# A change to a kernel

A Trainium2 kernel in raw Bass. Each change is traced through the code before it is run; then its result is given, and at the end why.

## The inputs

The reference program's inputs, by name, type and shape:

~~~text
L0_attn_x: float32 [4, 1024, 128]
L0_attn_qkv_w: float32 [384, 128]
L0_attn_proj_w: float32 [128, 128]
L0_attn_proj_b: float32 [128]
L0_attn_slopes: float32 [16]
L0_ffn_gate: float32 [8, 128]
L0_ffn_corr_bias: float32 [8]
L0_ffn_w1: float32 [8, 64, 64]
L0_ffn_w2: float32 [8, 64, 64]
L0_ffn_fc1_w: float32 [64, 128]
L0_ffn_fc2_w: float32 [128, 64]
L0_ffn_up_w: float32 [512, 128]
L0_ffn_down_w: float32 [128, 512]
~~~

## The kernel

This version passes the check below. Parts that the changes do not touch are left out, as marked.

~~~python
from contextlib import ExitStack
import numpy as np
import concourse.bass as bass
from concourse import mybir
F32 = mybir.dt.float32
BF16 = mybir.dt.bfloat16
ALU = mybir.AluOpType
ACT = mybir.ActivationFunctionType
AX = mybir.AxisListType
P = 128
BATCH, SEQ, DIM = 4, 1024, 128
HEADS = 16
HD = DIM // HEADS
HALF = HD // 2
EXPERTS, LATENT, INTER, SHARED = 8, 64, 64, 512
GROUPS = 2
PER_GROUP = EXPERTS // GROUPS
HIDDEN = SHARED + EXPERTS * INTER
HT = HIDDEN // P
ST = SHARED // P
CHUNK = 512
TILES = CHUNK // P
CHUNKS = BATCH * SEQ // CHUNK
HALVES = SEQ // CHUNK
GH = 4
HG = HEADS // GH
NGRP = BATCH * HG
KT = SEQ // P
PARTS = 3
VW = HD + 1
EPS = 1e-5
SCALE = HD ** -0.5
QK_ROWS = PARTS * PARTS * HD
SHIFT_ROW = QK_ROWS
PLAIN_K = SHIFT_ROW + PARTS
BIAS_ROW = 96
BIAS_ROWS = PARTS + KT * PARTS + PARTS
FULL_K = BIAS_ROW + BIAS_ROWS
SHIFT_LIMIT = 32.0
SLOTS = 3
PSTEPS = 4
FILL_FROM = 8
UNITS = KT * GH
ROUTE_STEPS = 15
class Chunk:
    def __init__(self, pair, k):
        self.pair, self.k = pair, k
        self.n = 2 * pair + k
        self.batch = pair + k // 2
        self.half = k % 2
        self.seen = self.batch + 1
        self.loads_ahead = not (isinstance(self.n, int) and self.n + 2 >= CHUNKS)
        self.at_least = self.n if isinstance(pair, int) else 2 + k
    def next(self, by=1):
        return Chunk(self.pair, self.k + by)
# ... lines 56 to 65 left out
def shape_constants():
# ... lines 67 to 73 left out
    block, r = pos // P, pos % P
# ... lines 75 to 84 left out
    for row in range(BIAS_ROWS):
        last = row >= BIAS_ROWS - PARTS
# ... lines 87 to 96 left out
def program(nc, io, consts, out):
    ctx = ExitStack()
    with ctx:
        def sb(name, shape, dt=F32):
            return ctx.enter_context(nc.sbuf_tensor(name, shape, dt))
        def sem(name):
            return ctx.enter_context(nc.semaphore(name))
        x1_dram = nc.dram_tensor("x1_scratch", [BATCH * SEQ, DIM], F32)
        part_dram = [nc.dram_tensor(f"{n}_parts", [PARTS, BATCH * DIM, SEQ], BF16) for n in "qk"]
        shift_dram = nc.dram_tensor("shift_parts", [PARTS, BATCH * HEADS, SEQ], BF16)
        v_dram = nc.dram_tensor("v_scratch", [NGRP, P, KT, GH * VW], F32)
        o_dram = nc.dram_tensor("o_scratch", [BATCH * HEADS, VW, SEQ], F32)
        x_tiles = io["L0_attn_x"].rearrange("b (h t p) c -> (b h) p t c", p=P, t=TILES)
        x1_tiles = x1_dram[:, :].rearrange("(n t p) c -> n p t c", p=P, t=TILES)
# ... lines 111 to 113 left out
        shift_group = shift_dram[:, :, :].rearrange("a (g j) t -> g a j t", j=GH)
        shift_heads = shift_dram[:, :, :].rearrange("a (b h) t -> a h b t", b=BATCH)
        shift_rows = shift_dram[:, :, :].rearrange("a (g j) (q r) -> g (j q) a r", j=GH, r=P)
        v_chunk = v_dram[:, :, :, :].rearrange("(b g) p (h k) c -> b h p g (k c)", b=BATCH, h=HALVES)
# ... lines 118 to 125 stand in the diff
        earlier = sb("earlier", [P, EXPERTS, EXPERTS])
        corr = sb("corr", [P, EXPERTS])
        proj_bias = sb("proj_bias", [P, DIM])
        w_in = sb("w_in", [P, HIDDEN])
        w_out = sb("w_out", [P, HT, DIM])
        gate_t = sb("gate_t", [P, P])
        qkv_t = sb("qkv_t", [P, 3, DIM])
        rot_t = sb("rot_t", [P, 2, DIM])
        proj_t = sb("proj_t", [P, DIM])
        headsum = sb("headsum", [P, HEADS], BF16)
        norm_max = sb("norm_max", [HEADS, 2, CHUNKS])
        bound_ok = sb("bound_ok", [1, 1], mybir.dt.int32)
        head_scale = sb("head_scale", [P, BATCH * HEADS, 3])
# ... lines 139 to 146 stand in the diff
            raw_up = tmp("raw_up", [P, ST, DIM])
            raw_w1 = tmp("raw_w1", [P, 4, LATENT])
# ... lines 149 to 154 left out
            raw_proj = tmp("raw_proj", [P, DIM])
# ... lines 156 to 165 left out
            bank = [own.enter_context(nc.psum_tensor(f"prep{i}", [P, CHUNK], F32)) for i in range(8)]
            prep_mm, prep_cp, prep_v = sem("prep_mm"), sem("prep_cp"), sem("prep_v")
            slopes = io["L0_attn_slopes"].rearrange("(a h) -> a h", a=1)
            br = slice(BIAS_ROW, FULL_K)
            loads = [
# ... lines 171 to 175 left out
                (raw_fc2[:, :], io["L0_ffn_fc2_w"]),
                (raw_down[:, :], io["L0_ffn_down_w"]),
# ... lines 178 to 183 stand in the diff
                (slope8[:, :].rearrange("p (b h) -> p b h", b=BATCH), slopes.unsqueeze(1).broadcast_to([P, BATCH, HEADS])),
                (diag[:, :, :], consts["diag"]),
                (headsum_f32[:, :], consts["headsum"]),
                (bias_f32[br, :, :], consts["biasrows"]),
                (bias_sel[br, :], consts["biassel"]),
            ]
            @block.sync
# ... lines 191 to 196 stand in the diff
                tr = nc.tensor.transpose
                for t in range(4):
                    tr(bank[0][:, t * P:(t + 1) * P], raw_up[:, t, :], ident[:, :])
                    tr(bank[1][0:LATENT, t * P:(t + 1) * P], raw_w1[:, t, :], ident[:, :])
                    tr(bank[2][:, t * P:(t + 1) * P], raw_down[:, t * P:(t + 1) * P], ident[:, :])
                tr(bank[3][0:LATENT, 0:P], raw_fc2[:, :], ident[:, :])
                tr(bank[3][:, P:P + EXPERTS], raw_gate[:, :], ident[0:EXPERTS, 0:EXPERTS])
                tr(bank[3][:, 2 * P:3 * P], raw_proj[:, :], ident[:, :])
                for s in range(3):
                    last = tr(bank[4][:, s * P:(s + 1) * P], raw_qkv[:, s, :], ident[:, :])
                last.then_inc(prep_mm, 1)
                pe.wait_ge(prep_cp, 1)
                nc.tensor.matmul(bank[5][:, :], raw_fc1[:, :], w1_t[:, :], start=True, stop=True)
                for t in range(4):
                    last = nc.tensor.matmul(bank[6][:, t * P:(t + 1) * P],
                                            raw_w2[:, 2 * t:2 * t + 2, :].rearrange("l e i -> l (e i)"),
                                            fc2_t[:, :], start=True, stop=True)
                last.then_inc(prep_mm, 1)
            @block.vector
            def _(dve):
                v = nc.vector
# ... lines 218 to 233 stand in the diff
                dve.wait_ge(prep_v, 1)
                v.tensor_copy(part_hi[:, :], slope8[:, :]).then_inc(prep_v, 1)
# ... lines 236 to 242 left out
                v.tensor_copy(head_scale[:, :, 0], slope8[:, :]).then_inc(prep_v, 1)
                dve.wait_ge(prep_v, 6)
                done = 6
                for side in range(2):
# ... lines 247 to 249 left out
                    for i, part in enumerate((part_mid, part_low)):
                        done += 1
                        dve.wait_ge(prep_v, done)
                        dst = (rest1, head_scale[:, :, 1 + side])[i]
                        src = (rest2, rest1)[i]
# ... lines 255 to 268 left out
def token_pass(nc, sem, number, env):
    first = number == 1
    ident, earlier, corr = env["ident"], env["earlier"], env["corr"]
    w_in, w_out, gate_t = env["w_in"], env["w_out"], env["gate_t"]
    headsum = env["headsum"]
    qkv_t, rot_t, proj_t, proj_bias = env["qkv_t"], env["rot_t"], env["proj_t"], env["proj_bias"]
    RT = HT - ST
    with ExitStack() as own:
        def sb(name, shape, dt=F32):
            return own.enter_context(nc.sbuf_tensor(f"p{number}_{name}", shape, dt))
        def ps(name, shape):
            return own.enter_context(nc.psum_tensor(f"p{number}_{name}", shape, F32))
        def s(name):
            return sem(f"p{number}_{name}")
# ... lines 283 to 319 left out
        x_loaded = [s("x_loaded0"), s("x_loaded1")]
        half_set = s("half_set")
        rstd_ready = [s("rstd_ready"), s("rstd2_ready")]
        norm_step, norm_ready, turned, xt_ready = s("norm_step"), s("norm_ready"), s("turned"), s("xt_ready")
# ... lines 324 to 327 left out
        sq_pool, sq_act = s("squared_by_pool"), s("squared_by_act")
        ffn_made, res_ready, res_stored = s("ffn_made"), s("res_ready"), s("res_stored")
# ... lines 330 to 375 stand in the diff
                sp.wait_ge(v_ready, c.n + 1)
                for g in range(HG):
                    sp.dma_start(env["v_chunk"][c.batch, c.half][:, g], v_ext[:, g].rearrange("p t c -> p (t c)")
                                 ).then_inc(v_stored, 16)
                for side in range(2):
                    sp.wait_ge(parts_ready[side], c.n + 1)
                    sp.dma_start(env["part_chunk"][side][c.batch, c.half], parts[:, side]
# ... lines 383 to 401 stand in the diff
                    load(c.next(2))
                if first and c.at_least >= 1:
                    store_qkv(c.next(-1))
                sp.wait_ge(res_ready, c.n + 1)
                sp.dma_start((env["x1_tiles"] if first else env["out_tiles"])[c.n], res[:, :, :]
                             ).then_inc(res_stored, 16)
# ... lines 408 to 418 left out
        def _(pe):
# ... lines 420 to 493 left out
            def norms(c):
                pe.wait_ge(squares_ready, c.n + 1)
                pe.wait_ge(v_ready, c.n + 1)
                pe.wait_ge(turn_ready, 4 * c.n + 4)
                for side in range(2):
                    last = nc.tensor.matmul(ps_q[0:HEADS, side, :], headsum[:, :], squares[:, side, :],
# ... lines 500 to 506 stand in the diff
                gate(Chunk(0, 0))
                turn_gate(Chunk(0, 0))
            def body(c, end):
# ... lines 510 to 537 left out
        def _(act):
            def copy(dst, src):
                return nc.scalar.activation(dst, src, ACT.Copy)
# ... lines 541 to 620 left out
            def lead():
                take_xt(Chunk(0, 0))
                take_logits(Chunk(0, 0))
                exp_logits(Chunk(0, 0))
            def tail(c):
# ... lines 626 to 631 stand in the diff
        def _(pool):
            def power(c, which, step):
                pool.wait_ge(step, 4 * c.n + 4)
                nc.gpsimd.tensor_tensor(rstd[:, which, :], veps[:, which, :], minus_half[:, :],
                                        ALU.pow).then_inc(rstd_ready[which], 1)
            def square(c, m):
# ... lines 638 to 640 left out
                nc.gpsimd.tensor_tensor(hid[:, m, :], relu[:, m, :], relu[:, m, :], ALU.mult).then_inc(sq_pool, 1)
            def k_side(c):
                pool.wait_ge(turn_ready, 4 * c.n + 4)
                nc.gpsimd.tensor_tensor(roped[:, 1, :], turn_a[:, 1, :], turn_b[:, 1, :], ALU.add).then_inc(k_sum, 1)
# ... lines 645 to 650 left out
            def square_qk(c):
                pool.wait_ge(rope_step, 4 * c.n + 1)
                pool.wait_ge(k_sum, c.n + 1)
                if c.at_least >= 1:
                    pool.wait_ge(norms_made, c.n)
                nc.gpsimd.tensor_tensor(squares[:, :, :], roped[:, :, :], roped[:, :, :],
                                        ALU.mult).then_inc(squares_ready, 1)
# ... lines 658 to 675 left out
                        power(c.next(2), 0, norm_step)
                    power(c, 1, norm2_step)
# ... lines 678 to 684 stand in the diff
            v = nc.vector
            def moments(src, which, step, n):
# ... lines 687 to 689 left out
                last.then_inc(step, 1)
                dve.wait_ge(step, at + 1)
# ... lines 692 to 694 left out
                v.tensor_tensor(var_n[:, which, :], stats[:, which, :, 2], stats[:, which, :, 5],
                                ALU.add).then_inc(step, 1)
                dve.wait_ge(step, at + 2)
                v.tensor_scalar(mean[:, which, :], mean2[:, which, :], 0.5, None, ALU.mult)
                v.tensor_tensor(apart2[:, which, :], apart[:, which, :], apart[:, which, :], ALU.mult)
                v.tensor_scalar(var_in[:, which, :], var_n[:, which, :], 1.0 / DIM, EPS, ALU.mult,
                                ALU.add).then_inc(step, 1)
                dve.wait_ge(step, at + 3)
                v.scalar_tensor_tensor(out=veps[:, which, :], in0=apart2[:, which, :], scalar=0.25,
                                       in1=var_in[:, which, :], op0=ALU.mult, op1=ALU.add).then_inc(step, 1)
            def centre(src, dst, which, n, t):
                if t == 0:
                    dve.wait_ge(rstd_ready[which], n + 1)
# ... lines 708 to 714 stand in the diff
                v.tensor_tensor(o_norm[:, :], o_in[:, c.half, :], rden[:, c.half, :], ALU.mult).then_inc(o_ready, 1)
                v.tensor_tensor(x_biased[:, :, :], x_in[:, c.half],
                                proj_bias[:, :].unsqueeze(1).broadcast_to([P, TILES, DIM]),
# ... lines 718 to 726 left out
            def norm(c):
# ... lines 728 to 731 left out
                src = x_ln[:, c.half] if first else x[:, c.half]
# ... lines 733 to 799 left out
            def scale(c, m):
# ... lines 801 to 816 left out
            def rotary(c):
# ... lines 818 to 832 left out
                v.tensor_copy(parts[:, 0, 0, :], roped[:, 0, :]).then_inc(rope_step, 1)
                dve.wait_ge(rope_step, 4 * c.n + 2)
                v.tensor_tensor(left[:, 0, :], roped[:, 0, :], parts[:, 0, 0, :], ALU.subtract).then_inc(rope_step, 1)
                dve.wait_ge(rope_step, 4 * c.n + 3)
                v.tensor_copy(parts[:, 0, 1, :], left[:, 0, :]).then_inc(rope_step, 1)
                dve.wait_ge(rope_step, 4 * c.n + 4)
                v.tensor_tensor(parts[:, 0, 2, :], left[:, 0, :], parts[:, 0, 1, :],
                                ALU.subtract).then_inc(parts_ready[0], 1)
            def largest_norms(c):
                dve.wait_ge(norms_made, c.n + 1)
# ... lines 843 to 852 stand in the diff
                if first:
# ... lines 854 to 859 stand in the diff
            def body(c, end):
                if not first and not end:
# ... lines 862 to 879 left out
            def tail(c):
                if first:
                    largest_norms(c.next(-1))
                    for t in range(TILES):
                        norm2(c, t)
# ... lines 885 to 890 stand in the diff
            at = HD * (PARTS * a + b)
# ... lines 892 to 911 stand in the diff
        product = sb("product", [HEADS, BATCH])
        both = sb("both", [HEADS, 2, BATCH])
        bound = sb("bound", [HEADS, BATCH])
        half = sb("half", [HEADS, BATCH])
        within = sb("within", [HEADS, BATCH])
        all_within = sb("all_within", [HEADS, 1])
        minus = sb("minus", [HEADS, BATCH])
# ... lines 919 to 928 stand in the diff
        def _(pool):
            nc.gpsimd.memset(half[:, :], 0.5).then_inc(half_set, 1)
            pool.wait_ge(half_set, 1)
            pool.wait_ge(step, 2)
            nc.gpsimd.tensor_tensor(bound[:, :], product[:, :], half[:, :], ALU.pow).then_inc(rooted, 1)
        @block.tensor
        def _(pe):
            pe.wait_ge(judged, 1)
            nc.tensor.transpose(ps[0:1, 0:HEADS], all_within[:, :], ident[0:HEADS, 0:HEADS]).then_inc(turned, 1)
# ... lines 938 to 944 stand in the diff
            v.tensor_tensor(product[:, :], both[:, 0, :], both[:, 1, :], ALU.mult).then_inc(step, 1)
            dve.wait_ge(rooted, 1)
            v.tensor_scalar(within[:, :], bound[:, :], SHIFT_LIMIT, None, ALU.is_le).then_inc(step, 1)
            dve.wait_ge(step, 3)
            v.tensor_reduce(all_within[:, :], within[:, :], AX.X, ALU.min).then_inc(judged, 1)
            v.tensor_scalar(minus[:, :], bound[:, :], -1.0, None, ALU.mult).then_inc(step, 1)
            dve.wait_ge(step, 4)
            v.tensor_copy(hi[:, :], minus[:, :]).then_inc(step, 1)
            dve.wait_ge(step, 5)
            v.tensor_copy(part[:, 0, :], hi[:, :])
            v.tensor_tensor(left[:, :], minus[:, :], hi[:, :], ALU.subtract).then_inc(step, 1)
            dve.wait_ge(step, 6)
            v.tensor_copy(mid[:, :], left[:, :]).then_inc(step, 1)
            dve.wait_ge(step, 7)
            v.tensor_copy(part[:, 1, :], mid[:, :])
            v.tensor_tensor(part[:, 2, :], left[:, :], mid[:, :], ALU.subtract).then_inc(step, 1)
            dve.wait_ge(step, 8)
            for a in range(PARTS):
                for b in range(BATCH):
                    last = v.tensor_scalar(shift[:, a, b, :], zeros[:, :], part[:, a, b:b + 1], None, ALU.add)
# ... lines 965 to 976 stand in the diff
        def sb(name, shape, dt=F32):
# ... lines 978 to 984 stand in the diff
        rest = sb("rest", [UNITS, P])
# ... lines 986 to 999 stand in the diff
                    load_parts(sp, env, g + 1, q_op, k_op, loaded)
                    sp.wait_ge(shift_ready, g + 1)
                    sp.dma_start(env["shift_rows"][g], shift[:, :, :]).then_inc(shift_stored, 16)
# ... lines 1003 to 1012 stand in the diff
                with pe.Fori(0, NGRP) as g:
                    pe.wait_ge(loaded, 16 * PART_LOADS * (g + 1))
                    pe.wait_ge(bias_set, g + 1)
                    for j in range(GH):
                        for qt in range(KT):
                            u = KT * j + qt
                            pe.wait_ge(reduced, UNITS * g + u + 1)
                            for lo, hi, behind in pieces(qt * P):
                                rows = FULL_K if behind else PLAIN_K
                                last = nc.tensor.matmul(scores[:, u % 2, lo:hi], q_op[0:rows, j, qt * P:(qt + 1) * P],
                                                        k_op[0:rows, j, lo:hi], start=True, stop=True)
                            last.then_inc(scores_made, 1)
                    pe.wait_ge(reduced, UNITS * (g + 1) + 2)
                    nc.tensor.transpose(ps_t[0:UNITS, 0:P], largest[:, :], ident[:, :]).then_inc(turned, 1)
        @block.vector
# ... lines 1028 to 1039 stand in the diff
                            u = KT * j + qt
                            dve.wait_ge(scores_made, UNITS * g + u + 1)
                            block_at = scores[:, u % 2, qt * P:(qt + 1) * P]
                            v.scalar_tensor_tensor(out=block_at, in0=diag[:, 1, :],
                                                   scalar=now[:, par, j, 0:1], in1=block_at,
                                                   op0=ALU.mult, op1=ALU.add).then_inc(diag_added, 1)
# ... lines 1046 to 1049 left out
                    dve.wait_ge(turned, g + 1)
                    v.tensor_scalar(largest_t[:, :], ps_t[0:UNITS, 0:P], -1.0, None, ALU.mult).then_inc(part_step, 1)
# ... lines 1052 to 1060 left out
                    v.tensor_tensor(shift[:, 2, :], rest[:, :], shift[:, 1, :], ALU.subtract).then_inc(shift_ready, 1)
# ... lines 1062 to 1067 left out
def attention(nc, sem, env):
    diag, head_scale = env["diag"], env["head_scale"]
    with ExitStack() as own:
        def sb(name, shape, dt=F32):
# ... lines 1072 to 1087 stand in the diff
        o_ready, o_stored = s("o_ready"), s("o_stored")
        block = own.enter_context(nc.Block())
        def in_groups(eng, body):
            body(0, 0, 0, False)
            with eng.Fori(0, NGRP // 2 - 1) as pair:
                body(2 * pair + 1, 1, pair, False)
                body(2 * pair + 2, 0, pair + 1, False)
# ... lines 1095 to 1113 stand in the diff
                    sp.wait_ge(scores_made, UNITS * (g + 1))
                    load(g + 2, par)
# ... lines 1116 to 1137 stand in the diff
                    rows = PLAIN_K if ahead else FULL_K
                    last = nc.tensor.matmul(scores[:, u % SLOTS, lo:hi], k_op[par][0:rows, j, kt * P:(kt + 1) * P],
                                            q_op[par][0:rows, j, lo:hi], start=True, stop=True)
                last.then_inc(scores_made, 1)
            def weigh(g, par, seen, kt, half):
                if half == 0:
                    pe.wait_ge(slots_free, SLOTS + UNITS * g + GH * (kt + 1))
                    if kt == 0:
                        pe.wait_ge(v_loaded[par], 16 * (seen + 1))
                if kt == 0:
                    pe.wait_ge(o_ready, 2 * g + 1 + half)
# ... lines 1149 to 1171 left out
        def _(dve):
            v = nc.vector
            def take_scales(g, par):
                v.tensor_copy(now[:, par], head_scale[:, bass.ds(GH * g, GH), :]).then_inc(now_set, 1)
            def read_acc(g):
                dve.wait_ge(steps_free, KT * (g + 1) + PSTEPS)
                dve.wait_ge(o_stored, 16 * GH * g + 1)
                v.tensor_copy(o_out[:, 0:CHUNK], acc[:, 0:CHUNK]).then_inc(o_ready, 1)
                v.tensor_copy(o_out[:, CHUNK:SEQ], acc[:, CHUNK:SEQ]).then_inc(o_ready, 1)
            def body(g, par, seen, end):
                for u in range(UNITS):
                    kt, j = divmod(u, GH)
                    if u == GH + 2 and (not isinstance(g, int) or g > 0):
                        read_acc(g - 1)
                    dve.wait_ge(scores_made, UNITS * g + u + 1)
                    block_at = scores[:, u % SLOTS, kt * P:(kt + 1) * P]
                    v.scalar_tensor_tensor(out=block_at, in0=diag[:, 0, :], scalar=now[:, par, j, 0:1],
# ... lines 1189 to 1206 stand in the diff
        def _(act):
            with act.Fori(0, NGRP) as g:
                for u in range(UNITS):
                    kt, j = divmod(u, GH)
                    if j == 0:
                        act.wait_ge(steps_free, KT * g + kt + 1)
                    act.wait_ge(diag_added, UNITS * g + u + 1)
                    nc.scalar.activation(weights[:, kt % PSTEPS, j, :], scores[:, u % SLOTS, :],
                                         ACT.Exp).then_inc(slots_free, 1)
# ... lines 1216 to 1218 left out
def kernel(**inputs):
# ... lines 1220 to 1222 left out
    arrays, io, consts = {}, {}, {}
    for name in _INS:
        a = np.ascontiguousarray(inputs[name])
        arrays[f"in_{name}_dram"] = a
        io[name] = nc.dram_tensor(f"in_{name}_dram", a.shape, mybir.dt.from_np(a.dtype), kind="ExternalInput").ap()
    for name, a in shape_constants().items():
        arrays[f"const_{name}"] = a
        consts[name] = nc.dram_tensor(f"const_{name}", a.shape, mybir.dt.from_np(a.dtype), kind="ExternalInput").ap()
# ... lines 1231 to 1234 left out
~~~

## The check

Each version is built for the chip and then run in the instruction-level simulator with its race detector on. The run must end, and the outputs must be finite and agree with the reference within bounds. A version can fail by a data race, a semaphore race, a deadlock, NaN or inf, wrong values, a read of memory that it has not written, or a refusal by the build. The simulator fills memory that was never written with NaN and refuses most reads of bytes that still belong to an earlier tile.

## Change 1, to the kernel above

~~~diff
--- before.py
+++ after.py
@@ -118,8 +118,8 @@
         v_group = v_dram[:, :, :, :]
         o_group = o_dram[:, :, :].rearrange("(g j) r t -> g j r t", j=GH)
         rden_dram = nc.dram_tensor("rden_scratch", [BATCH * HEADS, SEQ], F32)
-        den_half = o_dram[:, :, :].rearrange("n r (h t) -> h n r t", h=HALVES)[:, :, HD, :]
-        rden_half = rden_dram[:, :].rearrange("n (h t) -> h n t", h=HALVES)
+        den_batch = o_dram[:, :, :].rearrange("(b j) r (e t) -> b j e r t", b=BATCH, t=P)[:, :, :, HD, :]
+        rden_batch = rden_dram[:, :].rearrange("(b j) (e t) -> b j e t", b=BATCH, t=P)
         rden_chunk = rden_dram[:, :].rearrange("(b j) (h t) -> b h j t", b=BATCH, h=HALVES)
         o_chunk = o_dram[:, :, :].rearrange("(b j) r (h t) -> b h j r t", b=BATCH, h=HALVES)
         ident = sb("ident", [P, P])
@@ -139,8 +139,23 @@
         diag = sb("diag", [P, 2, P])
         bias_rows = sb("bias_rows", [P, 2, SEQ], BF16)
         bias_sel = sb("bias_sel", [P, 8])
+        x_ln = sb("x_ln", [P, 2, TILES, DIM])
+        rope = sb("rope", [P, 4, SEQ])
+        q_op = [sb(f"q_op{i}", [P, GH, SEQ], BF16) for i in range(2)]
+        k_op = [sb(f"k_op{i}", [P, GH, SEQ], BF16) for i in range(2)]
+        zeros = sb("zeros", [HEADS, SEQ], BF16)
+        x_in = sb("x_in", [P, 2, TILES, DIM])
+        o_in = sb("o_in", [P, 2, CHUNK])
+        rden = sb("rden", [P, 2, CHUNK])
+        den_all = sb("den_all", [P, BATCH, P])
+        den_rec = sb("den_rec", [P, BATCH, P])
+        ln_loaded, rope_loaded = [sem("ln_loaded0"), sem("ln_loaded1")], sem("rope_loaded")
+        qk_loaded = [sem("qk_loaded0"), sem("qk_loaded1")]
+        in_loaded = [sem("in_loaded0"), sem("in_loaded1")]
+        den_loaded, den_turned, den_stored = sem("den_loaded"), sem("den_turned"), sem("den_stored")
+        shift_stored = sem("shift_stored")
         w_ready = sem("w_ready")
-        c_loaded = sem("c_loaded")
+        c_loaded, t_loaded = sem("c_loaded"), sem("t_loaded")
         with nc.Block() as block, ExitStack() as own:
             def tmp(name, shape, dt=F32):
                 return own.enter_context(nc.sbuf_tensor(name, shape, dt))
@@ -178,6 +193,8 @@
                 (raw_gate[:, :], io["L0_ffn_gate"]),
                 (raw_qkv[:, :, :], io["L0_attn_qkv_w"].rearrange("(s p) c -> p s c", p=P)),
                 (raw_proj[:, :], io["L0_attn_proj_w"]),
+            ]
+            table_loads = [
                 (earlier[:, :, :], consts["earlier"].rearrange("p (a b) -> p a b", a=EXPERTS)),
                 (corr[:, :], io["L0_ffn_corr_bias"].rearrange("(a h) -> a h", a=1).broadcast_to([P, EXPERTS])),
                 (proj_bias[:, :], io["L0_attn_proj_b"].rearrange("(a h) -> a h", a=1).broadcast_to([P, DIM])),
@@ -191,6 +208,26 @@
             def _(sp):
                 for dst, src in loads:
                     sp.dma_start(dst, src).then_inc(c_loaded, 16)
+                for dst, src in table_loads:
+                    sp.dma_start(dst, src).then_inc(t_loaded, 16)
+                for n in range(2):
+                    sp.dma_start(x_ln[:, n], x_tiles[n]).then_inc(ln_loaded[n], 16)
+                sp.dma_start(rope[:, :, :], consts["rope"]).then_inc(rope_loaded, 16)
+            @block.gpsimd
+            def _(pool):
+                for i in range(2):
+                    nc.gpsimd.memset(q_op[i][64:BIAS_ROW], 0.0)
+                    nc.gpsimd.memset(k_op[i][64:BIAS_ROW], 1.0)
+                nc.gpsimd.memset(zeros[:, :], 0.0)
+            @block.scalar
+            def _(act):
+                act.wait_ge(prep_mm, 1)
+                def copy(dst, src):
+                    return nc.scalar.activation(dst, src, ACT.Copy)
+                copy(w_in[:, 0:SHARED], bank[0][:, :])
+                copy(w_out[:, 0:ST, :], bank[2][:, :].rearrange("p (t n) -> p t n", n=DIM))
+                copy(proj_t[:, :], bank[3][:, 2 * P:3 * P])
+                copy(qkv_t[:, :, :], bank[4][:, 0:3 * P].rearrange("p (s n) -> p s n", n=DIM)).then_inc(w_ready, 1)
             @block.tensor
             def _(pe):
                 pe.wait_ge(c_loaded, 16 * len(loads))
@@ -218,16 +255,13 @@
                 dve.wait_ge(prep_mm, 1)
                 v.tensor_copy(w1_t[:, :], bank[1][0:LATENT, :])
                 v.tensor_copy(fc2_t[:, :], bank[3][0:LATENT, 0:P]).then_inc(prep_cp, 1)
-                v.tensor_copy(w_in[:, 0:SHARED], bank[0][:, :])
-                v.tensor_copy(w_out[:, 0:ST, :], bank[2][:, :].rearrange("p (t n) -> p t n", n=DIM))
                 v.memset(gate_t[:, EXPERTS:P], 0.0)
                 v.tensor_copy(gate_t[:, 0:EXPERTS], bank[3][:, P:P + EXPERTS])
-                v.tensor_copy(proj_t[:, :], bank[3][:, 2 * P:3 * P])
-                v.tensor_copy(qkv_t[:, :, :], bank[4][:, 0:3 * P].rearrange("p (s n) -> p s n", n=DIM))
                 src = bank[4][:, 0:2 * P].rearrange("p (s d) -> p s d", d=HD)
                 dst = rot_t[:, :, :].rearrange("p s (h d) -> p (s h) d", d=HD)
                 v.tensor_scalar(dst[:, :, 0:HALF], src[:, :, HALF:HD], -1.0, None, ALU.mult)
                 v.tensor_copy(dst[:, :, HALF:HD], src[:, :, 0:HALF])
+                dve.wait_ge(t_loaded, 16 * len(table_loads))
                 v.tensor_copy(bias_rows[br, :, :], bias_f32[br, :, :])
                 v.tensor_copy(headsum[:, :], headsum_f32[:, :])
                 v.tensor_scalar(slope8[:, :], slope8[:, :], 8.0, None, ALU.mult).then_inc(prep_v, 1)
@@ -330,46 +364,35 @@
         if first:
             xn2 = sb("xn2", [P, TILES, DIM])
             xn2_t = sb("xn2_t", [P, CHUNK])
-            rope = sb("rope", [P, 4, SEQ])
+            x_ln, ln_loaded, rope, rope_loaded = env["x_ln"], env["ln_loaded"], env["rope"], env["rope_loaded"]
             turn_a = sb("turn_a", [P, 2, CHUNK])
             turn_b = sb("turn_b", [P, 2, CHUNK])
             roped = sb("roped", [P, 2, CHUNK])
             left = sb("left", [P, 2, CHUNK])
-            x_ln = sb("x_ln", [P, 2, TILES, DIM])
             squares = sb("squares", [P, 2, CHUNK], BF16)
             parts = sb("parts", [P, 2, PARTS, CHUNK], BF16)
             v_ext = sb("v_ext", [P, HG, TILES, GH * VW])
-            rope_loaded, ones_set = s("rope_loaded"), s("ones_set")
+            ones_set = s("ones_set")
             norm2_step, norm2_ready, turned2, xt2_ready = s("norm2_step"), s("norm2_ready"), s("turned2"), s("xt2_ready")
             squares_ready, norms_made, norms_read = s("squares_ready"), s("norms_made"), s("norms_read")
             qk_made, turn_ready, rope_step = s("qk_made"), s("turn_ready"), s("rope_step")
             v_made, v_ready, v_stored = s("v_made"), s("v_ready"), s("v_stored")
-            ln_loaded = [s("ln_loaded0"), s("ln_loaded1")]
             k_sum, k_hi, k_rest, k_mid = s("k_sum"), s("k_hi"), s("k_rest"), s("k_mid")
             parts_ready, parts_stored = [s("q_parts"), s("k_parts")], [s("q_stored"), s("k_stored")]
         else:
-            x_in = sb("x_in", [P, 2, TILES, DIM])
+            x_in, o_in, rden, in_loaded = env["x_in"], env["o_in"], env["rden"], env["in_loaded"]
             x_biased = sb("x_biased", [P, TILES, DIM])
-            o_in = sb("o_in", [P, 2, CHUNK])
-            den_all = sb("den_all", [P, CHUNK])
-            den_rec = sb("den_rec", [P, CHUNK])
-            rden = sb("rden", [P, 2, CHUNK])
             o_norm = sb("o_norm", [P, CHUNK])
-            den_loaded, den_turned, den_stored = s("den_loaded"), s("den_turned"), s("den_stored")
             merged = s("merged")
             merge_step, o_ready, proj_made = s("merge_step"), s("o_ready"), s("proj_made")
         block = own.enter_context(nc.Block())
         @block.sync
         def _(sp):
             def load(c):
-                half = c.half
-                if first:
-                    sp.dma_start(x_ln[:, half], env["x_tiles"][c.n]).then_inc(ln_loaded[half], 16)
+                if first:
+                    sp.dma_start(x_ln[:, c.half], env["x_tiles"][c.n]).then_inc(ln_loaded[c.half], 16)
                 else:
-                    sp.dma_start(x_in[:, half], env["x1_tiles"][c.n]).then_inc(x_loaded[half], 16)
-                    sp.dma_start(o_in[:, half], env["o_chunk"][c.batch, half][:, 0:HD, :]).then_inc(x_loaded[half], 16)
-                    sp.dma_start(rden[:, half], env["rden_chunk"][c.batch, half].unsqueeze(1)
-                                 .broadcast_to([HEADS, HD, CHUNK])).then_inc(x_loaded[half], 16)
+                    load_merge(sp, env, c)
             def load_residual(c):
                 sp.dma_start(x[:, c.half], env["x_tiles"][c.n]).then_inc(x_loaded[c.half], 16)
             def store_qkv(c):
@@ -383,19 +406,12 @@
                                  ).then_inc(parts_stored[side], 16)
             def lead():
                 if first:
-                    sp.dma_start(rope[:, :, :], env["consts"]["rope"]).then_inc(rope_loaded, 16)
-                else:
-                    for h in range(HALVES):
-                        sp.dma_start(den_all[64 * h:64 * h + 64, :], env["den_half"][h]).then_inc(den_loaded, 16)
-                    sp.wait_ge(den_turned, 1)
-                    for h in range(HALVES):
-                        sp.dma_start(env["rden_half"][h], den_rec[64 * h:64 * h + 64, :]).then_inc(den_stored, 16)
-                    sp.wait_ge(den_stored, 16 * HALVES)
-                load(Chunk(0, 0))
-                load(Chunk(0, 1))
-                if first:
                     load_residual(Chunk(0, 0))
                     load_residual(Chunk(0, 1))
+                else:
+                    load_sums(sp, env, BATCH - 1)
+                    store_reciprocals(sp, env, BATCH - 1)
+                    sp.wait_ge(env["den_stored"], 16 * BATCH)
             def body(c, end):
                 if not end and c.loads_ahead:
                     sp.wait_ge(norm_ready if first else merged, c.n + 1)
@@ -500,7 +516,7 @@
                                             start=True, stop=True)
                 last.then_inc(norms_made, 1)
             def lead():
-                pe.wait_ge(env["w_ready"], 1)
+                pe.wait_ge(env["w_ready"], 2)
                 if not first:
                     project(Chunk(0, 0))
                 turn(Chunk(0, 0))
@@ -626,6 +642,10 @@
                 if first:
                     take_xt2(c)
                     take_v(c)
+                    act.wait_ge(rope_step, 4 * c.n + 1)
+                    act.wait_ge(k_sum, c.n + 1)
+                    act.wait_ge(norms_made, c.n)
+                    nc.scalar.activation(squares[:, :, :], roped[:, :, :], ACT.Square).then_inc(squares_ready, 1)
                     k_parts(c)
             in_chunks(act, lead, body, tail)
         @block.gpsimd
@@ -678,7 +698,6 @@
             def tail(c):
                 if first:
                     k_side(c)
-                    square_qk(c)
             in_chunks(pool, lead, body, tail)
         @block.vector
         def _(dve):
@@ -708,7 +727,7 @@
                 return v.tensor_scalar(dst[:, t, :], src[:, t, :], mean[:, which, t:t + 1],
                                        rstd[:, which, t:t + 1], ALU.subtract, ALU.mult)
             def normalise_o(c):
-                dve.wait_ge(x_loaded[c.half], 48 * c.seen)
+                dve.wait_ge(in_loaded[c.half], 48 * c.seen)
                 if c.at_least >= 1:
                     dve.wait_ge(proj_made, c.n)
                     dve.wait_ge(merge_step, c.n)
@@ -843,10 +862,8 @@
                 v.tensor_reduce(env["norm_max"][:, :, bass.ds(c.n, 1)].rearrange("h s c -> h (s c)"), ps_q[0:HEADS, :, :],
                                 AX.X, ALU.max).then_inc(norms_read, 1)
             def lead():
-                dve.wait_ge(env["w_ready"], 1)
+                dve.wait_ge(env["w_ready"], 2)
                 if not first:
-                    dve.wait_ge(den_loaded, 16 * HALVES)
-                    v.reciprocal(den_rec[:, :], den_all[:, :]).then_inc(den_turned, 1)
                     normalise_o(Chunk(0, 0))
                     merge(Chunk(0, 0))
                 norm(Chunk(0, 0))
@@ -854,6 +871,7 @@
                     norm(Chunk(0, 1))
                 else:
                     normalise_o(Chunk(0, 1))
+                    reciprocals(nc, dve, env, BATCH - 1)
                 route(Chunk(0, 0))
                 if first:
                     dve.wait_ge(rope_loaded, 16)
@@ -885,6 +903,20 @@
                     rotary(c)
                     largest_norms(c)
             in_chunks(dve, lead, body, tail)
+def load_merge(sp, env, c):
+    half, loaded = c.half, env["in_loaded"][c.half]
+    sp.dma_start(env["x_in"][:, half], env["x1_tiles"][c.n]).then_inc(loaded, 16)
+    sp.dma_start(env["o_in"][:, half], env["o_chunk"][c.batch, half][:, 0:HD, :]).then_inc(loaded, 16)
+    sp.dma_start(env["rden"][:, half], env["rden_chunk"][c.batch, half].unsqueeze(1)
+                 .broadcast_to([HEADS, HD, CHUNK])).then_inc(loaded, 16)
+def load_sums(sp, env, batch):
+    sp.dma_start(env["den_all"][:, batch], env["den_batch"][batch]).then_inc(env["den_loaded"], 16)
+def reciprocals(nc, dve, env, batch):
+    dve.wait_ge(env["den_loaded"], 16 * (batch + 1))
+    nc.vector.reciprocal(env["den_rec"][:, batch], env["den_all"][:, batch]).then_inc(env["den_turned"], 1)
+def store_reciprocals(sp, env, batch):
+    sp.wait_ge(env["den_turned"], batch + 1)
+    sp.dma_start(env["rden_batch"][batch], env["den_rec"][:, batch]).then_inc(env["den_stored"], 16)
 def load_parts(sp, env, group, q_op, k_op, loaded):
     for a in range(PARTS):
         for b in range(PARTS):
@@ -892,20 +924,24 @@
             sp.dma_start(q_op[at:at + HD], env["part_group"][0][group, b]).then_inc(loaded, 16)
             sp.dma_start(k_op[at:at + HD], env["part_group"][1][group, a]).then_inc(loaded, 16)
 PART_LOADS = 2 * PARTS * PARTS
-def fill_bias_row(nc, env, now, ops, n):
+def on_vector(nc):
+    return lambda out, in_, factor: nc.vector.tensor_scalar(out, in_, factor, None, ALU.mult)
+def on_scalar(nc):
+    return lambda out, in_, factor: nc.scalar.activation(out, in_, ACT.Copy, scale=factor)
+def fill_bias_row(multiply, env, now, ops, n):
     br = slice(BIAS_ROW, FULL_K)
     j, side = divmod(n, 2)
-    return nc.vector.tensor_scalar(ops[side][br, j, :], env["bias_rows"][br, side, :],
-                                   now[br, j, 1 + side:2 + side], None, ALU.mult)
-def fill_bias_rows(nc, env, now, ops):
+    return multiply(ops[side][br, j, :], env["bias_rows"][br, side, :], now[br, j, 1 + side:2 + side])
+def fill_bias_rows(multiply, env, now, ops):
     for n in range(2 * GH):
-        last = fill_bias_row(nc, env, now, ops, n)
+        last = fill_bias_row(multiply, env, now, ops, n)
     return last
 def pieces(limit):
     cuts = sorted({0, CHUNK, SEQ, limit})
     return [(lo, hi, hi <= limit) for lo, hi in zip(cuts, cuts[1:])]
 def bound_shift(nc, sem, env):
     norm_max, bound_ok, ident = env["norm_max"], env["bound_ok"], env["ident"]
+    head_scale, zeros = env["head_scale"], env["zeros"]
     with ExitStack() as own:
         def sb(name, shape, dt=F32):
             return own.enter_context(nc.sbuf_tensor(f"bs_{name}", shape, dt))
@@ -919,10 +955,9 @@
         left = sb("left", [HEADS, BATCH])
         hi, mid = sb("hi", [HEADS, BATCH], BF16), sb("mid", [HEADS, BATCH], BF16)
         part = sb("part", [HEADS, PARTS, BATCH])
-        zeros = sb("zeros", [HEADS, SEQ], BF16)
         shift = sb("shift", [HEADS, PARTS, BATCH, SEQ], BF16)
         ps = own.enter_context(nc.psum_tensor("bs_ps", [P, CHUNK], F32))
-        step, rooted, turned, stored = sem("bs_step"), sem("bs_rooted"), sem("bs_turned"), sem("bs_stored")
+        step, rooted, turned = sem("bs_step"), sem("bs_rooted"), sem("bs_turned")
         half_set, ready, judged = sem("bs_half_set"), sem("bs_ready"), sem("bs_judged")
         block = own.enter_context(nc.Block())
         @block.gpsimd
@@ -938,7 +973,6 @@
         @block.vector
         def _(dve):
             v = nc.vector
-            v.memset(zeros[:, :], 0.0)
             v.tensor_reduce(both[:, :, :], norm_max[:, :, :].rearrange("h s (b c) -> h s b c", c=HALVES),
                             AX.X, ALU.max).then_inc(step, 1)
             dve.wait_ge(step, 1)
@@ -965,12 +999,15 @@
             last.then_inc(ready, 1)
             dve.wait_ge(turned, 1)
             v.tensor_reduce(bound_ok[:, :], ps[0:1, 0:HEADS], AX.X, ALU.min).then_inc(step, 1)
+        @block.scalar
+        def _(act):
+            fill_bias_rows(on_scalar(nc), env, head_scale, (env["q_op"][0], env["k_op"][0]))
         @block.sync
         def _(sp):
+            load_parts(sp, env, 0, env["q_op"][0], env["k_op"][0], env["qk_loaded"][0])
             sp.wait_ge(ready, 1)
             for a in range(PARTS):
-                sp.dma_start(env["shift_heads"][a], shift[:, a]).then_inc(stored, 16)
-            sp.wait_ge(stored, 16 * PARTS)
+                sp.dma_start(env["shift_heads"][a], shift[:, a]).then_inc(env["shift_stored"], 16)
 def exact_maxima(nc, sem, env):
     ident, diag, head_scale, bound_ok = env["ident"], env["diag"], env["head_scale"], env["bound_ok"]
     with ExitStack() as own:
@@ -978,7 +1015,7 @@
             return own.enter_context(nc.sbuf_tensor(f"mx_{name}", shape, dt))
         def s(name):
             return sem(f"mx_{name}")
-        q_op, k_op = sb("q_op", [P, GH, SEQ], BF16), sb("k_op", [P, GH, SEQ], BF16)
+        q_op, k_op = env["q_op"][1], env["k_op"][1]
         now = sb("now", [P, 2, GH, 3])
         largest = sb("largest", [P, UNITS])
         largest_t = sb("largest_t", [UNITS, P])
@@ -986,14 +1023,14 @@
         shift = sb("shift", [UNITS, PARTS, P], BF16)
         scores = own.enter_context(nc.psum_tensor("mx_scores", [P, 2, SEQ], F32))
         ps_t = own.enter_context(nc.psum_tensor("mx_ps_t", [P, CHUNK], F32))
-        loaded, rows_set, now_set, bias_set = s("loaded"), s("rows_set"), s("now_set"), s("bias_set")
+        loaded, now_set, bias_set = s("loaded"), s("now_set"), s("bias_set")
         scores_made, diag_added, reduced = s("scores_made"), s("diag_added"), s("reduced")
         turned, part_step, shift_ready, shift_stored = s("turned"), s("part_step"), s("shift_ready"), s("shift_stored")
         block = own.enter_context(nc.Block())
         @block.sync
         def _(sp):
             with sp.If(sp.value_load(bound_ok[0:1, 0:1], min_val=0, max_val=1) == 0):
-                sp.wait_ge(rows_set, 1)
+                sp.wait_ge(env["shift_stored"], 16 * PARTS)
                 load_parts(sp, env, 0, q_op, k_op, loaded)
                 with sp.Fori(0, NGRP - 1) as g:
                     sp.wait_ge(scores_made, UNITS * (g + 1))
@@ -1003,10 +1040,6 @@
                 sp.wait_ge(shift_ready, NGRP)
                 sp.dma_start(env["shift_rows"][NGRP - 1], shift[:, :, :]).then_inc(shift_stored, 16)
                 sp.wait_ge(shift_stored, 16 * NGRP)
-        @block.gpsimd
-        def _(pool):
-            nc.gpsimd.memset(q_op[64:BIAS_ROW], 0.0)
-            nc.gpsimd.memset(k_op[64:BIAS_ROW], 1.0).then_inc(rows_set, 1)
         @block.tensor
         def _(pe):
             with pe.If(pe.value_load(bound_ok[0:1, 0:1], min_val=0, max_val=1) == 0):
@@ -1028,12 +1061,11 @@
         def _(dve):
             with dve.If(dve.value_load(bound_ok[0:1, 0:1], min_val=0, max_val=1) == 0):
                 v = nc.vector
-                dve.wait_ge(rows_set, 1)
                 v.memset(largest[:, :], 0.0).then_inc(reduced, 2)
                 def fill(g, par):
                     v.tensor_copy(now[:, par], head_scale[:, bass.ds(GH * g, GH), :]).then_inc(now_set, 1)
                     dve.wait_ge(now_set, g + 1)
-                    fill_bias_rows(nc, env, now[:, par], (q_op, k_op)).then_inc(bias_set, 1)
+                    fill_bias_rows(on_vector(nc), env, now[:, par], (q_op, k_op)).then_inc(bias_set, 1)
                 def group(g, par, end):
                     for j in range(GH):
                         for qt in range(KT):
@@ -1072,16 +1104,16 @@
             return own.enter_context(nc.sbuf_tensor(f"at_{name}", shape, dt))
         def s(name):
             return sem(f"at_{name}")
-        q_op = [sb(f"q_op{i}", [P, GH, SEQ], BF16) for i in range(2)]
-        k_op = [sb(f"k_op{i}", [P, GH, SEQ], BF16) for i in range(2)]
+        q_op, k_op = env["q_op"], env["k_op"]
         now = sb("now", [P, 2, GH, 3])
         v_op = [sb(f"v_op{i}", [P, KT, GH * VW]) for i in range(2)]
         weights = sb("weights", [P, PSTEPS, GH, SEQ])
         o_out = sb("o_out", [P, SEQ])
+        start = sb("start", [1, 3])
         scores = own.enter_context(nc.psum_tensor("at_scores", [P, SLOTS, SEQ], F32))
         acc = own.enter_context(nc.psum_tensor("at_acc", [P, SEQ], F32))
-        qk_loaded, v_loaded = [s("qk_loaded0"), s("qk_loaded1")], [s("v_loaded0"), s("v_loaded1")]
-        rows_set, now_set, bias_set = s("rows_set"), s("now_set"), s("bias_set")
+        qk_loaded, v_loaded = env["qk_loaded"], [s("v_loaded0"), s("v_loaded1")]
+        now_set, bias_set = s("now_set"), s("bias_set")
         scores_made, diag_added = s("scores_made"), s("diag_added")
         slots_free = s("slots_free")
         steps_free = s("steps_free")
@@ -1095,19 +1127,22 @@
             body(NGRP - 1, 1, NGRP // 2 - 1, True)
         @block.sync
         def _(sp):
+            def load_shift(g, par):
+                sp.dma_start(q_op[par][SHIFT_ROW:PLAIN_K], env["shift_group"][g]).then_inc(qk_loaded[par], 16)
             def load(g, par):
                 load_parts(sp, env, g, q_op[par], k_op[par], qk_loaded[par])
-                sp.dma_start(q_op[par][SHIFT_ROW:PLAIN_K], env["shift_group"][g]).then_inc(qk_loaded[par], 16)
+                load_shift(g, par)
             def load_v(g, par):
                 sp.dma_start(v_op[par][:, :, :], env["v_group"][g]).then_inc(v_loaded[par], 16)
             def store(g):
                 sp.wait_ge(o_ready, 2 * g + 4)
                 for j in range(GH):
                     sp.dma_start(env["o_group"][g, j], o_out[32 * j:32 * j + VW, :]).then_inc(o_stored, 16)
-            sp.wait_ge(rows_set, 1)
-            for g in range(2):
-                load(g, g)
-                load_v(g, g)
+            sp.wait_ge(env["shift_stored"], 16 * PARTS)
+            load_shift(0, 0)
+            load_v(0, 0)
+            load(1, 1)
+            load_v(1, 1)
             with sp.Fori(0, NGRP // 2 - 1) as pair:
                 for par in range(2):
                     g = 2 * pair + par
@@ -1116,22 +1151,29 @@
                     sp.wait_ge(steps_free, KT * (g + 1) + PSTEPS)
                     load_v(g + 2, par)
                     store(g)
-            for par in range(2):
-                store(NGRP - 2 + par)
+            for b in range(BATCH - 1):
+                load_sums(sp, env, b)
+            store(NGRP - 2)
+            for b in range(BATCH - 1):
+                store_reciprocals(sp, env, b)
+            sp.wait_ge(env["den_stored"], 16 * (BATCH - 1))
+            load_merge(sp, env, Chunk(0, 0))
+            load_merge(sp, env, Chunk(0, 1))
+            store(NGRP - 1)
             sp.wait_ge(o_stored, 16 * GH * NGRP + 1)
         @block.gpsimd
         def _(pool):
-            nc.gpsimd.memset(q_op[0][64:BIAS_ROW], 0.0).then_inc(slots_free, SLOTS)
-            nc.gpsimd.memset(q_op[1][64:BIAS_ROW], 0.0).then_inc(steps_free, PSTEPS)
-            nc.gpsimd.memset(k_op[0][64:BIAS_ROW], 1.0).then_inc(o_stored, 1)
-            nc.gpsimd.memset(k_op[1][64:BIAS_ROW], 1.0).then_inc(rows_set, 1)
+            nc.gpsimd.memset(start[:, 0:1], 0.0).then_inc(slots_free, SLOTS)
+            nc.gpsimd.memset(start[:, 1:2], 0.0).then_inc(steps_free, PSTEPS)
+            nc.gpsimd.memset(start[:, 2:3], 0.0).then_inc(o_stored, 1)
         @block.tensor
         def _(pe):
             def score(g, par, seen, u):
                 kt, j = divmod(u, GH)
                 if u == 0:
                     pe.wait_ge(qk_loaded[par], 16 * (PART_LOADS + 1) * (seen + 1))
-                    pe.wait_ge(bias_set, g + 1)
+                    if not (isinstance(g, int) and g == 0):
+                        pe.wait_ge(bias_set, g)
                 before = {0: 2, 1: 3, 2: 1}.get(u, u + 1)
                 pe.wait_ge(slots_free, UNITS * g + before)
                 for lo, hi, ahead in pieces((kt + 1) * P):
@@ -1189,18 +1231,18 @@
                                            in1=block_at, op0=ALU.mult, op1=ALU.add).then_inc(diag_added, 1)
                     if u == FILL_FROM - 1 and not end:
                         take_scales(g + 1, 1 - par)
+                    if end and u % FILL_FROM == FILL_FROM - 1 and u // FILL_FROM < BATCH - 1:
+                        reciprocals(nc, dve, env, u // FILL_FROM)
                     n = (u - FILL_FROM) // 2
                     if u >= FILL_FROM and u % 2 == 0 and n < 2 * GH and not end:
                         if n == 0:
                             dve.wait_ge(now_set, g + 2)
-                        row = fill_bias_row(nc, env, now[:, 1 - par], (q_op[1 - par], k_op[1 - par]), n)
+                        row = fill_bias_row(on_vector(nc), env, now[:, 1 - par], (q_op[1 - par], k_op[1 - par]), n)
                         if n == 2 * GH - 1:
                             row.then_inc(bias_set, 1)
             v.memset(acc[:, :], 0.0).then_inc(o_ready, 2)
             take_scales(0, 0)
-            dve.wait_ge(rows_set, 1)
             dve.wait_ge(now_set, 1)
-            fill_bias_rows(nc, env, now[:, 0], (q_op[0], k_op[0])).then_inc(bias_set, 1)
             in_groups(dve, body)
             read_acc(NGRP - 1)
         @block.scalar
~~~

### Trace

1. The hunks in order.
 - DRAM views: `den_half`/`rden_half` become `den_batch`/`rden_batch`, per batch.
 - Persistent buffers and semaphores: `x_ln`, `rope`, `q_op`, `k_op`, `zeros`, `x_in`, `o_in`, `rden`, `den_all`, `den_rec`, with their semaphores; `t_loaded` is new.
 - Prep loads: split into `loads` and `table_loads`, followed by `x_ln` and `rope` loads.
 - Prep engines: Pool memsets the operands and ScalarE copies four banks with a `w_ready` increment. DVE loses those copies and gains a `t_loaded` wait.
 - Token pass: shared buffers, new `lead` on sync, `w_ready` threshold 2, last `squares` on ScalarE, `in_loaded`, and `reciprocals(3)` on DVE.
 - Helpers: `load_merge`, `load_sums`, `reciprocals`, `store_reciprocals`, `multiply`.
 - `bound_shift`: bias rows by ScalarE, group 0 parts loaded, `shift_stored` not waited for.
 - `exact_maxima`: uses operand pair 1, `rows_set` gone.
 - `attention`: `start` tile, early `load_shift`, `bias_set` counts down by one, denominators and first merge loads at the end.

2. Views. HEADS = 16, HD = 8, VW = 9. `den_batch[b]` is [16, 8, 128], and `den_all[:, b]` is [128, 128]; both hold 16384 elements, and row `HD` = 8 is the last of 9. A 3-D side beside a 2-D side also occurs in the kept `o_in` load ([16, 8, 512] into [128, 512]). Partition p is head p // 8, block p % 8, and `rden_batch` writes back with the same order. `rden_chunk` reads the same [head, position] layout. The indices agree.

3. Prep loads. The PE waits `16 * len(loads)`, and its transposes read raw weights listed in `loads` plus whatever the omitted lines hold. DVE reads `bias_f32`, `headsum_f32` and `slope8` only after `dve.wait_ge(t_loaded, 16 * len(table_loads))`. Both waits take the whole total, so no partial sum can meet them. `x_ln` and `rope` are persistent, so a DMA running past the block keeps its destination, and `ln_loaded[n]` has one load in flight each.

4. Prep banks. Both ScalarE and DVE start from `prep_mm` 1. ScalarE reads bank 0, 2, 3, 4; DVE reads bank 1, 3, 3, 4, 4. Does anything separate `copy(qkv_t..., bank[4])` from DVE's `rot_t` reads of bank 4? No printed semaphore does. The Trainium skill's PSUM page says that ScalarE and VectorE reads of the same bank and quadrant collide, reads against reads included. Both are reads, so the bytes do not conflict in the happens-before sense. Whether the simulator raises the collision is not settled by the code. This stays a possible B.

5. `w_ready`. ScalarE adds 1; the DVE increment is among omitted lines. The two printed waits ask for 2, the complete count if DVE adds 1 as the old threshold implies. Either order of the increments leads to the same full value.

6. Last chunk squares. Pool makes 7 increments of `squares_ready`, ScalarE the eighth. ScalarE waits `norms_made` 7, and norms(6) itself waited `squares_ready` 7, so the engines' increments are ordered. Inputs are covered by `rope_step` 29 and `k_sum` 8. The PE tail is omitted, so its place of norms(6) cannot be checked; DVE's tail begins with `largest_norms(c.next(-1))`, which needs the same product.

7. `bound_shift`. `at` reaches 8 * 8 = 64, so parts fill rows 0 to 71, shift rows 72 to 74, bias rows 96 to 125. Pool prepared rows 64 to 95 in prep, two blocks earlier. ScalarE writes rows from 96, DMA writes rows below 72: disjoint. `head_scale[br, j, 1 + side:2 + side]` is a per-partition scale, finished in prep, and group 0 is heads 0 to 3. A pointer scale is legal on ScalarE by its skill page.
   BIAS_ROWS = 3 + 24 + 3 = 30, so FULL_K = 126.

8. `bs_shift` leaves scope while its DMAs may still read it. Does attention overwrite it first? With stack placement, about 196 to 384 bytes of small tiles precede it, and it spans 24576 bytes. `at_now` occupies the first 96 bytes and lies before it. `v_op` (two of 1152 bytes) is loaded after `sp.wait_ge(env["shift_stored"], 16 * PARTS)`. `weights` follows scores, which need `qk_loaded[0]` = 304, including `load_shift`, issued after that wait. `o_out` and `start` lie above 67 KiB, beyond it. No early write reaches it. In the exact path, `largest` at bytes 96 to 224 could touch it under unpadded placement; that path depends on `bound_ok`.

9. `exact_maxima` on pair 1: q rows 72 to 74 are zero from prep, so the shift adds nothing. `load(1, 1)` comes later. This closes.

10. `bias_set`. Group 0 is filled in `bound_shift`. Body 0 fills group 1 and increments to 1; the PE for group 1 waits 1, for group 8 waits 8, for group 15 waits 15. `qk_loaded[0]` receives 18 loads before and one shift: 19 * 16. Both agree.

11. End of attention. After the loop, `load_sums` runs for b = 0, 1, 2, covering groups 0 to 11. Are their stores complete? `store(13)` waited `o_ready` 30, and `read_acc(13)` waited `o_stored` 64 * 13 + 1 = 833, so groups 0 to 12 have landed. The source bytes are ordered.
   Deadlock: `read_acc(14)` sits at u = 6 of body 15, before `reciprocals(0)` at u = 7, so `store(14)` does not block on it. `load_merge` follows `den_stored` 48, the total of three. No cycle.

12. `den_loaded`. Sync runs `for b in range(BATCH - 1): load_sums(sp, env, b)` with no wait between, and each does `.then_inc(env["den_loaded"], 16)`. DVE then does `dve.wait_ge(env["den_loaded"], 16 * (batch + 1))`: 16 at u = 7, 32 at u = 15, 48 at u = 23. Can 16 be met by something other than load 0? All three loads are in flight on one semaphore. The Trainium skill's DMA page states that completion is not FIFO per issuing engine and that such a wait can pass on a later DMA's engine completions; it asks for one semaphore per in-flight slot. Load 1's early engine completions can help fill the 16, and `reciprocal(den_all[:, 0])` may then read before load 0 lands. Nothing else orders load 0 before u = 7: `store(14)` does not wait for it.

13. The rest of pass 2. `load_sums(3)` is alone in flight, and its wait for 64 is the total. `den_stored` 64 is the total too. DVE reaches `reciprocals(3)` after chunk 0 and 1 work, whose inputs came from attention, so sync's wait is met. The other shared counters, `in_loaded[half]`, carry one chunk at a time and wait `48 * c.seen`. Space: about 74 KiB becomes persistent, of which 32 KiB was in attention before; the total cannot be formed from the printed lines.

14. Weighing. Step 12 is present on every schedule as an ambiguous wait: thresholds 16 and 32 can be met by different increments of three unordered DMAs. The bank sharing of step 4 is earlier in time but read against read, and only the hardware rule names it. The forecast is a semaphore race on `den_loaded`, with the bank collision next, and some chance that same-queue completions are accepted as ordered.

Verdict before the run: it fails with a semaphore race (chance of passing: 30 in 100).

### Result

The version failed with a data race.

~~~text
PsumBankConflict: PSUM bank conflict (core 0): Activation READ(prep3) and the earlier DVE READ(prep3) both use PSUM bank 3, partitions 0-31, and nothing orders them: the earlier instruction is DVE instruction #4 and engine Activation is only synchronized with DVE instructions through #0.
Prior Instruction I-120 : DVE TensorCopy out=[dt.float32@gate_t_set:[[128, 128], [1, 8]]] in=[dt.float32@prep3_set+128:[[512, 128], [1, 8]]] 
Current Instruction I-85 : ACT Activation out=[dt.float32@proj_t_set:[[128, 128], [1, 128]]] in=[dt.float32@prep3_set+256:[[512, 128], [1, 128]], 0, 1, 0] func=ActivationFunctionType.Copy 
~~~

## Trying a fix

Step 4 found this fault. The message takes its bank 3 pair: the `gate_t` copy, DVE instruction #4, against the ScalarE copy into `proj_t`, ordered only through #0. Bank 4 has the same slip. ScalarE must follow DVE's last read of either bank; one semaphore serves both.

~~~diff
--- before.py
+++ after.py
@@ -181,4 +181,5 @@
             bank = [own.enter_context(nc.psum_tensor(f"prep{i}", [P, CHUNK], F32)) for i in range(8)]
             prep_mm, prep_cp, prep_v = sem("prep_mm"), sem("prep_cp"), sem("prep_v")
+            banks_read = sem("banks_read")
             slopes = io["L0_attn_slopes"].rearrange("(a h) -> a h", a=1)
             br = slice(BIAS_ROW, FULL_K)
@@ -227,4 +228,5 @@
                 copy(w_in[:, 0:SHARED], bank[0][:, :])
                 copy(w_out[:, 0:ST, :], bank[2][:, :].rearrange("p (t n) -> p t n", n=DIM))
+                act.wait_ge(banks_read, 1)
                 copy(proj_t[:, :], bank[3][:, 2 * P:3 * P])
                 copy(qkv_t[:, :, :], bank[4][:, 0:3 * P].rearrange("p (s n) -> p s n", n=DIM)).then_inc(w_ready, 1)
@@ -261,5 +263,5 @@
                 dst = rot_t[:, :, :].rearrange("p s (h d) -> p (s h) d", d=HD)
                 v.tensor_scalar(dst[:, :, 0:HALF], src[:, :, HALF:HD], -1.0, None, ALU.mult)
-                v.tensor_copy(dst[:, :, HALF:HD], src[:, :, 0:HALF])
+                v.tensor_copy(dst[:, :, HALF:HD], src[:, :, 0:HALF]).then_inc(banks_read, 1)
                 dve.wait_ge(t_loaded, 16 * len(table_loads))
                 v.tensor_copy(bias_rows[br, :, :], bias_f32[br, :, :])
~~~

The increment sits on DVE's last printed read of banks 3 and 4, before its `t_loaded` wait, and ScalarE waits for it before touching either bank. DVE waits for nothing from ScalarE there, so no cycle arises. One semaphore is added. The ambiguous `den_loaded` thresholds of 16 and 32 from step 12 are a separate fault that the early stop hid. They make a second failure more likely than a pass. Chance of passing: 27 in 100.

The patched version failed with a semaphore race.

~~~text
SemaphoreRace: DVE (I-5518) waits for semaphore $107 den_loaded >= 16, which can be met by SP (I-4085) (incremented it to 16) and also by SP (I-4087) (incremented it to 48): on hardware the wait may pass after either.
~~~

### A second try, on top of the first

The first fault is gone; the run now stops at one that it hid, in `attention`. DVE (I-5518) waits for `den_loaded` at 16, which SP's I-4085 or SP's I-4087 can meet. Step 12 found this: `load_sums` issues three loads with no wait between, and `reciprocals` asks for 16, 32 and 48. The added line `dve.wait_ge(env["den_loaded"], 16 * (batch + 1))` set it off; 32 has the same slip. A repair that keeps the one semaphore can make each wait cover every load in flight. For batches 0 to 2 that is `16 * (BATCH - 1)` = 48; for batch 3, whose load is issued one block later, it is 64. Raising the threshold in the helper mends both calls, keeps the three loads together and needs no extra semaphore.

~~~diff
--- before.py
+++ after.py
@@ -915,5 +915,5 @@
     sp.dma_start(env["den_all"][:, batch], env["den_batch"][batch]).then_inc(env["den_loaded"], 16)
 def reciprocals(nc, dve, env, batch):
-    dve.wait_ge(env["den_loaded"], 16 * (batch + 1))
+    dve.wait_ge(env["den_loaded"], 16 * max(batch + 1, BATCH - 1))
     nc.vector.reciprocal(env["den_rec"][:, batch], env["den_all"][:, batch]).then_inc(env["den_turned"], 1)
 def store_reciprocals(sp, env, batch):
~~~

Only all three loads can give 48, and the fourth is issued after the attention block, so it is ordered after these waits; 64 is again the total. No deadlock arises: sync issues the three loads once `store(13)` is issued, before it waits in `store(14)`, and `read_acc(14)` precedes the first wait on DVE. `den_stored` is awaited at full totals. The remaining risk is a fault further on, in pass 2 or in lines left out. Chance of passing: 77 in 100.

The patched version passed the check.

The run confirms that no ordering fault is reported any more; the version was not run on a chip. Both waits cure their faults. The first try says that ScalarE must follow DVE's last read of either bank; an order in the other direction would also remove the fault. `banks_read` gives up the overlap of the `proj_t` and `qkv_t` copies with DVE's reads, and also holds the bank 3 copy behind the bank 4 reads. The threshold of 48 makes `reciprocals(0)` wait for loads 1 and 2; a semaphore per load would also serve.

## Why change 1 failed

The rule for the banks is in the Trainium skill's PSUM page and in the first message: two engines may not use one bank and quadrant unordered, reads included. Before the change the copies stood on DVE's one in-order queue.

The second run adds the rule for counts. Among DMAs on one semaphore, an increment that a wait did not count is safe only when it is ordered after the wait or after the increments that were counted. The loads of `den_loaded` are DMAs whose completions nothing orders, so another load's increments can fill the count. Before the change this `den_loaded` had one wait in its pass, for the full `16 * HALVES`.

A chip can be harmed when the reads overlap in time: the skill page measured `PSUM_COLLISION` and wrong data for a ScalarE read against a VectorE read. This kernel on a chip: not run.

The trace in hindsight. Step 4 found the missing order but left it as "a possible B". It argued "Both are reads, so the bytes do not conflict", although the page it cited includes reads against reads. It also tested only `bank[4]`, after listing both engines on bank 3. The two `prep_mm` waits and the absence of any printed wait between the copies already showed the conflict.

Step 14 then ranked the `den_loaded` race first, although that race comes at the end of attention and the shared banks stand in the first block, on every schedule. Its words "only the hardware rule names it" are false: the check itself reports the unordered reads.

Step 12 holds, and the second run reported its race. In the patched version `16 * max(batch + 1, BATCH - 1)` gives 48, 48, 48 and 64, each the full total issued by then.

Two sizes in the trace are off, without effect on the result. The persistent tiles of step 13 add up to 70 KiB per partition, not about 74. In step 8, under the same unpadded placement, `o_out` starts at 96 + 2304 + 65536 = 67936 bytes, which is about 66.3 KiB and still beyond `bs_shift`.

To carry over. When work on PSUM is split between two engines, list the banks and quadrants each engine reads or writes after their common wait. Any bank and quadrant on both lists needs an order between the engines, even for reads of disjoint columns. When several unordered DMAs are in flight on one semaphore, wait for their full total, or give each its own semaphore.
